# A change to a kernel

A Trainium2 kernel in Tile. Each change is traced through the code before it is run; then its result is given, and at the end why.

## The inputs

From the reference program:

~~~python
kernel_name = 'mk_gnn_resnorm_d1_gnn_r8_db2771'
_drawn_inputs = setup_inputs
def setup_inputs(seed: int=0):
    np.random.seed(seed)
    _w = jnp.asarray
    def _rec_inputs():
        import jax
        import jax.numpy as jnp
        _gk = jax.random.key(seed)
        x = -0.000202 + 1 * jax.random.normal(jax.random.fold_in(_gk, 1), (6250, 128), jnp.float32)
        _s = jax.random.randint(jax.random.fold_in(_gk, 2), (100000,), 0, 6250, jnp.int32)
        _d = jax.random.randint(jax.random.fold_in(_gk, 3), (100000,), 0, 6250, jnp.int32)
        _loop = jnp.arange(6250, dtype=jnp.int32)
        src = jnp.concatenate([_s, _d, _loop])
        dst = jnp.concatenate([_d, _s, _loop])
        _o = jnp.argsort(dst, stable=True)
        src = src[_o]
        dst = dst[_o]
        edge_attr_128 = -6.47781e-05 + 0.999943 * jax.random.normal(jax.random.fold_in(_gk, 11), (206250, 128), jnp.float32)
        return (x, src, dst, edge_attr_128)
    x, src, dst, edge_attr_128 = _rec_inputs()
    def _L0_gnn_setup():
        import jax, jax.numpy as jnp
        import numpy as np
        N_NODES = 6250
        N_EDGES = 200000
        DIM_H = 128
        N_HEADS = 8
        OUT_DIM = DIM_H // N_HEADS
        key = jax.random.key(seed)
        ks = jax.random.split(key, 7)
        scale = 1.0 / np.sqrt(DIM_H)
        return {'h': jax.random.normal(ks[0], (N_NODES, DIM_H), dtype=jnp.float32), 'edge_attr': jax.random.normal(ks[1], (N_EDGES, DIM_H), dtype=jnp.float32), 'WQ': jax.random.normal(ks[2], (DIM_H, DIM_H), dtype=jnp.float32) * scale, 'WK': jax.random.normal(ks[3], (DIM_H, DIM_H), dtype=jnp.float32) * scale, 'WV': jax.random.normal(ks[4], (DIM_H, DIM_H), dtype=jnp.float32) * scale, 'WE': jax.random.normal(ks[5], (DIM_H, DIM_H), dtype=jnp.float32) * scale, 'edge_index': jax.random.randint(ks[6], (2, N_EDGES), 0, N_NODES, dtype=jnp.int64)}
    _L0_gnn_all = _L0_gnn_setup()
    _L0_gnn_in = {k: v for k, v in _L0_gnn_all.items() if k in ('WQ', 'WK', 'WV', 'WE')}
    del _L0_gnn_all
    return {'x': x, 'src': src, 'dst': dst, 'edge_attr_128': edge_attr_128, 'L0_gnn_WQ': _L0_gnn_in['WQ'], 'L0_gnn_WK': _L0_gnn_in['WK'], 'L0_gnn_WV': _L0_gnn_in['WV'], 'L0_gnn_WE': _L0_gnn_in['WE']}
def setup_inputs(seed=0):
    import zlib
    import numpy as np
    out = dict(_drawn_inputs(seed))
    spreads = {}
    factors = {}
    for name, (base, spread) in spreads.items():
        noise = np.random.default_rng([zlib.crc32(name.encode()), seed]).standard_normal(out[name].shape)
        drawn = base * np.exp(spread * noise) if base else spread * noise
        out[name] = jnp.asarray(drawn.astype(out[name].dtype))
    for name, factor in factors.items():
        out[name] = (out[name] * factor).astype(out[name].dtype)
    return out
~~~

## The kernel

This version passes the check below.

~~~python
from contextlib import ExitStack
import concourse.bass as bass
import concourse.tile as tile
from concourse import mybir
from concourse.bass import ds
from concourse._compat import with_exitstack
F32 = mybir.dt.float32
I32 = mybir.dt.int32
BF16 = mybir.dt.bfloat16
U8 = mybir.dt.uint8
AF = mybir.ActivationFunctionType
ALU = mybir.AluOpType
AX = mybir.AxisListType
P = 128
N, E, D, H, DH = 6250, 206250, 128, 8, 16
NT = (E + P - 1) // P
EPAD = NT * P
B = 4
G = 4
HW = 64
HALF = 16
DRIFT = 24
LEFT, RIGHT = 1, 1
XC = LEFT + N + RIGHT
MW = D + H
CH = 8
GB = 13
XB = 12
LOCK = XB + 6
STEP = 3
GLEAD = 2
OHB = 3
TAIL = 8
NX = 7
LAST = NT - TAIL
QL = N // P
HEAD = 132
NG = (NT + G - 1) // G
AHEAD = 2
EB = 6
SLAG = 2
WT = 8
RC = 16
NJ = (NT + WT - 1) // WT
QW = 42
QP = 3
QROWS = QP * QW
QLOOK = 3
QREG = 16
COL0 = 26
COLP = (11,5)
COLN = 16
COLV = 70
COLL = 8
ROWB = 44
ROWR = 6
ROWN = 16
ROWL = 3
ROWW = 320
RING = 4096
MR = 3 * WT + 2
QR = 5
SUMS = 8
XT_AT = RING + P
NB = (N + P - 1) // P
def cut_batches():
    out, t = [], 0
    while t < NT:
        k = B
        if t >= NT - TAIL:
            k = 2 if NT - t > 3 else 1
        out.append(range(t, t + k))
        t += k
    return out
def column_tiles():
    batches = cut_batches()
    at = (COL0 + k * COLP[0] // COLP[1] for k in range(len(batches)))
    return [batches[b][-1] for b in at if b < len(batches) and batches[b][-1] < NT - TAIL - 4 * B]
def col_runs(v):
    n = len(column_tiles()) * (P - COLV, COLV)[v]
    return -(-n // (COLN * P))
def column_runs(srcT, v):
    import numpy as np
    cols = srcT.reshape(NT, P)[column_tiles()]
    cols = (cols[:, :P - COLV], cols[:, P - COLV:])[v].ravel()
    runs = np.zeros((col_runs(v) * P, COLN), cols.dtype)
    runs.ravel()[:len(cols)] = cols
    return np.ascontiguousarray(runs.reshape(col_runs(v), P, COLN).transpose(1, 0, 2).reshape(P, -1))
def row_tiles():
    batches = cut_batches()
    at = (ROWB + k * P // ROWR for k in range(len(batches)))
    return [batches[b][B - 2] for b in at if b < len(batches) and batches[b][-1] < NT - TAIL - 4 * B]
def row_runs():
    return -(-len(row_tiles()) * P // (ROWN * P))
def row_numbers(srcT):
    import numpy as np
    rows = srcT.reshape(NT, P)[row_tiles()].ravel()
    runs = np.zeros((row_runs() * P, ROWN), rows.dtype)
    runs.ravel()[:len(rows)] = rows
    return np.ascontiguousarray(runs.reshape(row_runs(), P, ROWN).transpose(1, 0, 2).reshape(P, -1))
def pair_of(t):
    return (t // (2 * G), t // G % 2) if t < LAST else (NT, 1)
def pair_start(k):
    return (2 * k * G * N + NT // 2) // NT - DRIFT
def window_start(t):
    k, half = pair_of(t)
    return QL * P + HW if k == NT else pair_start(k) + HALF * half
def q_built(j):
    return min(NB, (j * N // NJ + 3 * P - 1) // P)
@with_exitstack
def edge_attention(ctx: ExitStack, tc: tile.TileContext, x, xT, srcT, srcA, srcV, srcR, dstT, dstB, dst0, bnd, loB, onB, onQ, eaT,
                   wq, wkv, we, out, kv, qtab, qs, relD, relO):
    nc = tc.nc
    cp = ctx.enter_context(tc.tile_pool(name="const", bufs=1))
    xz = cp.tile([P, XC, 2], F32, name="xz")
    xT_sb = xz[:, :, 0]
    C0 = min(NT, HEAD)
    src_sb = [cp.tile([P, C0], I32, name="src0"), cp.tile([P, max(1, NT - C0)], I32, name="src1")]
    nc.sync.dma_start(src_sb[0], srcT[:, :C0])
    wkv_sb = cp.tile([D, 2 * D], F32, name="wkv_sb")
    nc.scalar.dma_start(wkv_sb, wkv)
    wq_sb = cp.tile([D, D], F32, name="wq_sb")
    we_sb = cp.tile([D, D], F32, name="we_sb")
    nc.scalar.dma_start(we_sb, we)
    nc.scalar.dma_start(wq_sb, wq)
    steps5 = cp.tile([MR, WT * HW], BF16, name="steps5")
    steps_q = cp.tile([QR, QROWS], BF16, name="steps_q")
    nc.sync.dma_start(steps_q, onQ)
    nc.sync.dma_start(steps5, onB)
    ones = cp.tile([P, 1], F32, name="ones")
    nc.vector.memset(ones, 1.0)
    minus = cp.tile([P, P], BF16, name="minus")
    iota_f = cp.tile([P, P], F32, name="iota_f")
    shift = cp.tile([P, 3 * P], F32, name="shift")
    ident = cp.tile([P, P], F32, name="ident")
    onehots = [cp.tile([P, 2, B, P], F32, name=f"onehot{i}") for i in range(OHB)]
    cnt_i = cp.tile([1, 1], I32, name="cnt_i")
    batches = cut_batches()
    nbat = len(batches)
    col_batches = [t // B for t in column_tiles()]
    row_batches = [t // B for t in row_tiles()]
    row_at = cp.tile([P, row_runs(), ROWN], I32, name="row_at")
    kv_flat = kv.rearrange("n f -> (n f)")
    col_at = [cp.tile([P, col_runs(v), COLN], I32, name=f"col_at{v}") for v in range(2)]
    def src_col(t):
        return src_sb[0][:, t:t + 1] if t < C0 else src_sb[1][:, t - C0:t - C0 + 1]
    with ExitStack() as fast:
        ip = fast.enter_context(tc.tile_pool(name="init", bufs=1))
        ep = fast.enter_context(tc.tile_pool(name="edges", bufs=EB))
        cuts = [XC * i // NX for i in range(NX + 1)]
        for i, (a, b) in enumerate(zip(cuts, cuts[1:])):
            st = ep.tile([P, CH * P], F32, name="ea")
            nc.sync.dma_start(st[:, :b - a], xT[:, a:b])
            if i % 2:
                nc.vector.tensor_copy(xT_sb[:, a:b], st[:, :b - a])
            else:
                nc.scalar.copy(xT_sb[:, a:b], st[:, :b - a])
        lo_sb = ip.tile([P, 2, 2], I32, name="lo_sb")
        nc.scalar.dma_start(lo_sb, loB.rearrange("(g p) h -> p g h", p=P))
        io_i = ip.tile([P, 3 * P], I32, name="io_i")
        nc.gpsimd.iota(io_i, pattern=[[1, 3 * P]], base=-P, channel_multiplier=-1)
        io2 = ip.tile([P, P], I32, name="io2")
        nc.gpsimd.iota(io2, pattern=[[1, P]], base=0, channel_multiplier=0)
        nc.vector.tensor_scalar(shift[:HW], io_i[:HW], 0, None, op0=ALU.is_equal)
        nc.vector.tensor_scalar(shift[HW:], io_i[HW:], HALF - HW, None, op0=ALU.is_equal)
        nc.vector.tensor_scalar(ident, io_i[:, P:2 * P], 0, None, op0=ALU.is_equal)
        nc.vector.tensor_scalar(minus, ident, -1.0, None, op0=ALU.mult)
        for h in range(2):
            for tl in onehots:
                nc.vector.memset(tl[:, h, :, HW - HW * h:P - HW * h], 0.0)
        nc.vector.tensor_copy(iota_f, io2)
        dB_sb = [ip.tile([P, WT * P], I32, name="dB_sb", bufs=1)]
        nc.scalar.dma_start(dB_sb[0][:min(P, NJ)], dstB[:min(P, NJ)])
        bnd_c = ip.tile([P, (NJ + P - 1) // P], I32, name="bnd_c")
        nc.scalar.dma_start(bnd_c, bnd[1:].rearrange("o (g p) -> p (o g)", p=P))
        starts = ip.tile([1, NJ], I32, name="starts")
        nc.scalar.dma_start(starts, dst0)
        bnd_r = ip.tile([1, NJ], I32, name="bnd_r")
        nc.scalar.dma_start(bnd_r, bnd[:1, :NJ])
        nc.vector.tensor_tensor(starts, starts, bnd_r, op=ALU.min)
        nc.vector.tensor_scalar(starts, starts, QP, None, op0=ALU.mult)
        third = ip.tile([P, 1], I32, name="third")
        nc.gpsimd.iota(third, pattern=[[0, 1]], base=0, channel_multiplier=21846)
        nc.vector.tensor_scalar(third, third, 16, None, op0=ALU.arith_shift_right)
        node = ip.tile([P, 1], F32, name="node")
        nc.vector.tensor_copy(node, third)
        cn = ip.tile([P, 16], F32, name="cn")
        nc.vector.memset(cn, 0.0)
        counts = []
        def count(rows, cl, vals, hi):
            nc.vector.tensor_scalar(cl, vals, 0.0, float(hi), op0=ALU.max, op1=ALU.min)
            nc.vector.tensor_tensor(cl, cl, vals, op=ALU.is_equal)
            nc.vector.tensor_reduce(cn[:rows, len(counts):len(counts) + 1], cl, axis=AX.X, op=ALU.add)
            counts.append(rows)
        def from_window(i):
            a, k = i * P, min(P, NJ - i * P)
            if i == len(dB_sb):
                dB_sb.append(ip.tile([P, WT * P], I32, name="dB_sb", bufs=1))
                nc.sync.dma_start(dB_sb[i][:k], dstB[a:a + k])
            yield
            d = dB_sb[i]
            w = ip.tile([P, 1], F32, name="wq0", bufs=2)
            nc.vector.tensor_tensor(w[:k], d[:k, :1], bnd_c[:k, i:i + 1], op=ALU.min)
            r = ip.tile([P, WT * P], BF16, name="relq", bufs=1)
            nc.vector.tensor_scalar(r[:k], d[:k], w[:k], None, op0=ALU.subtract)
            nc.sync.dma_start(relD[a:a + k, 0], r[:k])
            cl = ep.tile([P, CH * P], F32, name="ea")
            nc.vector.tensor_tensor(cl[:k], r[:k], r[:k], op=ALU.mult)
            r2 = ip.tile([P, WT * P], BF16, name="relq2", bufs=1)
            nc.scalar.copy(r2[:k], cl[:k])
            nc.sync.dma_start(relD[a:a + k, 1], r2[:k])
            yield
            v = ip.tile([P, WT * P], BF16, name="relv", bufs=1)
            nc.vector.tensor_tensor(v[:k], cl[:k], r2[:k], op=ALU.subtract)
            nc.sync.dma_start(relD[a:a + k, 2], v[:k])
            yield
            cl = ep.tile([P, CH * P], F32, name="ea")
            u = ip.tile([P, 2, WT * P], BF16, name="relo", bufs=1)
            nc.vector.tensor_tensor(u[:k, 0].rearrange("p (h e) -> p h e", h=2),
                                    d[:k].rearrange("p (h e) -> p h e", h=2),
                                    lo_sb[:k, i, :, None].to_broadcast([k, 2, WT * P // 2]), op=ALU.subtract)
            nc.sync.dma_start(relO[a:a + k, 0], u[:k, 0])
            nc.vector.tensor_tensor(cl[:k], u[:k, 0], u[:k, 0], op=ALU.mult)
            nc.scalar.copy(u[:k, 1], cl[:k])
            nc.sync.dma_start(relO[a:a + k, 1], u[:k, 1])
            yield
            v = ip.tile([P, WT * P], BF16, name="relv", bufs=1)
            nc.vector.tensor_tensor(v[:k], cl[:k], u[:k, 1], op=ALU.subtract)
            nc.sync.dma_start(relO[a:a + k, 2], v[:k])
            for rel, hi in ((r, QW - 1), (u[:, 0], HW - 1)):
                yield
                cl = ep.tile([P, CH * P], F32, name="ea")
                count(k, cl[:k], rel[:k], hi)
        def late_loads():
            if NT > C0:
                nc.sync.dma_start(src_sb[1], srcT[:, C0:])
        def count_inside():
            nc.vector.tensor_reduce(cn[:, :1], cn, axis=AX.X, op=ALU.add)
            pc = psT.tile([1, 1], F32, name="pc", tag="oT")
            nc.tensor.matmul(pc, cn[:, :1], ones, start=True, stop=True)
            nc.vector.tensor_copy(cnt_i, pc)
        gp = fast.enter_context(tc.tile_pool(name="gather", bufs=GB))
        wp = fast.enter_context(tc.tile_pool(name="work", bufs=3))
        rp = fast.enter_context(tc.tile_pool(name="rows", bufs=2))
        sp = fast.enter_context(tc.tile_pool(name="sums", bufs=7))
        psE = fast.enter_context(tc.tile_pool(name="psE", bufs=1, space=bass.MemoryType.PSUM))
        psQ = fast.enter_context(tc.tile_pool(name="psQ", bufs=1, space=bass.MemoryType.PSUM))
        psT = fast.enter_context(tc.tile_pool(name="psT", bufs=2, space=bass.MemoryType.PSUM))
        psA = fast.enter_context(tc.tile_pool(name="psA", bufs=2, space=bass.MemoryType.PSUM))
        psX = fast.enter_context(tc.tile_pool(name="psX", bufs=1, space=bass.MemoryType.PSUM))
        psM = fast.enter_context(tc.tile_pool(name="psM", bufs=1, space=bass.MemoryType.PSUM))
        rows5 = [cp.tile([MR, P], BF16, name=f"rows5{i}") for i in range(3)]
        for tl in rows5:
            nc.vector.memset(tl, 1.0)
        exp_p = psX.tile([P, B, H], F32, name="exp_p")
        def pair_bank(i, name, shape):
            pool, tag = ((psE, "eps"), (psT, "oT"), (psQ, "qps"), (psT, "oT"))[i % 4]
            return pool.tile(shape, F32, name=name, tag=tag)
        KB = 4
        def table(b0):
            st = ep.tile([P, CH * P], F32, name="ea").rearrange("p (k f) -> p k f", k=KB)
            blocks = range(b0, min(NB, b0 + KB))
            for b in blocks:
                n = min(P, N - b * P)
                ps = pair_bank(b, "kvacc", [P, 2 * D])
                made = nc.tensor.matmul(ps[:n], xT_sb[:, LEFT + b * P:LEFT + b * P + n], wkv_sb,
                                        start=True, stop=True)
                if b % 2:
                    nc.vector.tensor_copy(st[:n, b - b0, :], ps[:n])
                else:
                    nc.scalar.copy(st[:n, b - b0, :], ps[:n])
            full = [b for b in blocks if (b + 1) * P <= N]
            if full:
                nc.sync.dma_start(
                    kv[b0 * P:(b0 + len(full)) * P].rearrange("(b p) f -> p b f", p=P),
                    st[:, :len(full), :])
            if len(full) < len(blocks):
                b = blocks[-1]
                nc.sync.dma_start(kv[b * P:N], st[:N - b * P, b - b0, :])
                nc.sync.dma_start(kv[N:N + 1, :1], ones[:1])
            return made
        manual = []
        xbs, stores, norms, pending, ready, finished, loaded_x = {}, [], [], [], [], [], set()
        built, qwork, loaded, regs, rels = [], [], {}, [], {}
        def store_q(q, n, st):
            nc.sync.dma_start(qs[q * P * QP:(q * P + n) * QP].rearrange("(p s) f -> p s f", s=QP), st[:n])
            built.append(q)
        def q_parts(q):
            n = min(P, N - q * P)
            st = wp.tile([P, QP, D], BF16, name="qst", bufs=2)
            for i in range(QP):
                ps = psT.tile([P, D], F32, name="qrows", tag="oT")
                nc.tensor.matmul(ps[:n], xT_sb[:, LEFT + q * P:LEFT + q * P + n], wq_sb, start=True, stop=i == 0)
                for j in range(i):
                    nc.tensor.matmul(ps[:n], minus[:n, :n], st[:n, j, :], start=False, stop=j == i - 1)
                yield ps
                nc.scalar.copy(st[:n, i, :], ps[:n])
                if i < QP - 1:
                    yield ps
            store_q(q, n, st)
        def q_rows(q):
            n = min(P, N - q * P)
            ps = psT.tile([P, D], F32, name="qrows", tag="oT")
            nc.tensor.matmul(ps[:n], xT_sb[:, LEFT + q * P:LEFT + q * P + n], wq_sb, start=True, stop=True)
            yield ps
            st = wp.tile([P, QP, D], BF16, name="qst", bufs=2)
            r1 = wp.tile([P, D], F32, name="qr1", bufs=2)
            yield nc.vector.tensor_copy(st[:n, 0, :], ps[:n])
            yield nc.vector.tensor_tensor(r1[:n], ps[:n], st[:n, 0, :], op=ALU.subtract)
            yield nc.vector.tensor_copy(st[:n, 1, :], r1[:n])
            yield nc.vector.tensor_tensor(st[:n, 2, :], r1[:n], st[:n, 1, :], op=ALU.subtract)
            store_q(q, n, st)
        def build_q(until, now):
            while qwork or (now is not False and len(built) < until):
                if not qwork:
                    qwork.append((q_parts if manual else q_rows)(len(built)))
                if next(qwork[0], None) is None:
                    qwork.pop()
                if not now:
                    break
        def load_q(j):
            if j >= NJ or j in loaded:
                return
            if j % QREG == 0:
                regs[:] = nc.values_load_multi_w_load_instructions(
                    starts[0:1, j:min(NJ, j + QREG)], engines=(mybir.EngineType.SP,),
                    min_val=0, max_val=(N - QW) * QP,
                    skip_runtime_bounds_check_because="starts are bounded by bnd")[1]
            loaded[j] = wp.tile([QROWS, D], BF16, name="qw", bufs=QLOOK + 2)
            nc.sync.dma_start(loaded[j], qs[ds(regs[j % QREG], QROWS), :])
        rows_q = [cp.tile([QR, WT * P], BF16, name=f"rows_q{i}") for i in range(3)]
        for tl in rows_q:
            nc.vector.memset(tl, 1.0)
        def load_rel(c):
            if c < NJ and c not in rels:
                rels[c] = rows_q[c % 3]
                nc.sync.dma_start(rels[c][:3], relD[c])
        chunks, aggs, sums, st8, expanded = {}, {}, {}, {}, {}
        ohs, ohTs = {}, {}
        def load_chunk(c):
            if c in chunks or c * CH >= NT:
                return
            n = min(CH, NT - c * CH) * P
            tl = ep.tile([P, CH * P], F32, name="ea")
            nc.sync.dma_start(tl[:, :n], eaT[:, c * CH * P:c * CH * P + n])
            chunks[c] = tl
        def ea_tiles(t, n):
            load_chunk(t // CH)
            j = t % CH * P
            return chunks[t // CH][:, j:j + n * P]
        def lag(b):
            return max(STEP, 12 - (b - LOCK) // 32)
        col_tiles, xz_bytes = {}, xz.rearrange("p n z -> p (n z)").bitcast(U8)
        used = [0]
        copied, projected = [0, 0], []
        share = [P - COLV, COLV]
        ahead, read, at_hand = [[], []], [0, 0], [None, None]
        def addresses(v):
            while len(ahead[v]) < 2 and read[v] < len(col_batches) * share[v]:
                r = read[v] // COLN
                read[v] += COLN
                ahead[v].append(nc.values_load_multi_w_load_instructions(
                    col_at[v][r % P:r % P + 1, r // P],
                    engines=((mybir.EngineType.Activation, mybir.EngineType.DVE)[v],),
                    min_val=XT_AT + 8 * LEFT - 4, max_val=XT_AT + 8 * (LEFT + N - 1),
                    skip_runtime_bounds_check_because="edges name nodes")[1])
        def column(at, n, dt):
            at = at.with_bounds(min_val=XT_AT + 8 * LEFT - 4, max_val=XT_AT + 8 * (LEFT + N - 1),
                                guaranteed_mod_val=0, out_of_modulus=4)
            return xz_bytes[:, ds(at - XT_AT, n)].bitcast(dt)
        def due(b, v, part):
            n = int((b + part - 1 - COL0 + COLL) * COLP[1] * share[v] / COLP[0] + 1e-6) // (1 + v) * (1 + v)
            return min(n, len(col_batches) * share[v])
        def copy(v):
            c, (k, i) = copied[v] % COLN, divmod(copied[v], share[v])
            if c == 0:
                addresses(v)
                at_hand[v] = ahead[v].pop(0)
            copied[v] += 1 + v
            if k not in col_tiles:
                col_tiles[k] = wp.tile([P, P], F32, name="xcol", bufs=6)
            to, at = col_tiles[k], at_hand[v]
            if v:
                i += share[0]
                nc.vector.tensor_tensor(to.bitcast(I32)[:, i:i + 2], column(at[c], 8, I32),
                                        column(at[c + 1], 8, I32), op=ALU.bitwise_or)
            else:
                nc.scalar.copy(to[:, i:i + 1], column(at[c], 4, F32))
        def columns(b, part=1.0):
            while copied[0] < due(b, 0, part):
                copy(0)
        def run(b, part):
            left = due(b, 1, part) - copied[1]
            if left >= COLN // 2 or 0 < left == len(col_batches) * share[1] - copied[1]:
                for i in range(COLN // 2):
                    if i == COLN // 4:
                        yield
                    if copied[1] < len(col_batches) * share[1]:
                        copy(1)
        row_tile, row_done, row_reg = {}, [0], [None]
        row_total = len(row_batches) * P
        def load_single(b, part):
            due = min(int((b + part - ROWB + ROWL) * ROWR) + P, row_total)
            while row_done[0] < due:
                k, i = divmod(row_done[0], P)
                c = row_done[0] % ROWN
                if c == 0:
                    r = row_done[0] // ROWN
                    row_reg[0] = nc.values_load_multi_w_load_instructions(
                        row_at[r % P:r % P + 1, r // P], engines=(mybir.EngineType.SP,),
                        min_val=0, max_val=(N - 1) * 2 * D, skip_runtime_bounds_check_because="edges name nodes")[1]
                if k not in row_tile:
                    row_tile[k] = rp.tile([P, ROWW], F32, name="rowkv")
                nc.sync.dma_start(row_tile[k][i:i + 1, :2 * D + 1], kv_flat[ds(row_reg[0][c], 2 * D + 1)][None, :])
                row_done[0] += 1
        def place_rows(b):
            if b in row_batches:
                nc.scalar.copy(gathered[b][:, B - 2, :], row_tile.pop(row_batches.index(b))[:, :2 * D])
        def project_columns(b):
            if b not in col_batches:
                return
            g = gathered[b]
            k = col_batches.index(b)
            pk = psT.tile([P, 2 * D], F32, name="colkv", tag="oT")
            nc.tensor.matmul(pk, col_tiles.pop(k), wkv_sb, start=True, stop=True)
            projected.append((g, pk))
        def place_columns():
            while projected:
                g, pk = projected.pop()
                nc.scalar.copy(g[:, B - 1, :], pk)
        def gather(b, made=None):
            rows, f = (x, D) if b < XB else (kv[:N], 2 * D)
            g = gp.tile([P, B, 2 * D], F32, name="kvrows")
            for i, t in enumerate(batches[b]):
                if b in col_batches and i == B - 1 or b in row_batches and i == B - 2:
                    continue
                k = min(P, (E - t * P + 63) // 64 * 64)
                if k < P:
                    nc.vector.memset(g[k:, i, :], 0.0)
                ins = nc.gpsimd.indirect_dma_start(
                    out=g[:k, i, :f], out_offset=None, in_=rows,
                    in_offset=bass.IndirectOffsetOnAxis(ap=src_col(t)[:k], axis=0))
                if i == 0 and b >= LOCK:
                    made = expanded[b - lag(b)]
                if i == 0 and made is not None:
                    tc.add_manual_dep(ins.ins, made.ins.name,
                                      mybir.DependencyInfo(mybir.DependencyClass.Sync, mybir.DependencyReason.DATA),
                                      reason="gathers keep to TensorE's pace")
            return g
        def project(g, n):
            pt = psT.tile([P, B, P], F32, name="xtps", tag="oT")
            for i in range(n):
                nc.tensor.transpose(pt[:, i, :], g[:, i, :D], ident)
            xgT = wp.tile([P, B, P], F32, name="xgT", tag="kq", bufs=2)
            nc.scalar.copy(xgT[:, :n], pt[:, :n])
            for i in range(0, n, 2):
                k = min(2, n - i)
                pk = pair_bank(i // 2, "kvps", [P, 2, 2 * D])
                for j in range(k):
                    nc.tensor.matmul(pk[:, j, :], xgT[:, i + j, :], wkv_sb, start=True, stop=True)
                nc.scalar.copy(g[:, i:i + k, :], pk[:, :k, :])
        def pairs(b):
            return 2 if b % 2 == 0 and b + 1 < nbat and batches[b + 1][-1] < LAST else 1
        def load_rows(c):
            if c < NJ and c not in rows_in:
                rows_in.add(c)
                nc.sync.dma_start(rows5[c % 3][:3 * WT], relO[c].rearrange("r (t e) -> (r t) e", t=WT))
        marks, rows_in = {}, set()
        def stage_0(b):
            if b in ohs:
                return
            t0, n, k = batches[b][0], len(batches[b]), pairs(b)
            m = psT.tile([P, 2 * B, HW], F32, name="marks", tag="oT")
            n_ = n if k == 1 else 2 * B
            i0 = t0 % WT
            nc.tensor.matmul(m[:, :n_].rearrange("p t w -> p (t w)"), rows5[t0 // WT % 3],
                             steps5[:, i0 * HW:(i0 + n_) * HW], start=True, stop=True)
            oh = onehots[used[0] % OHB]
            used[0] += 1
            h = pair_of(t0)[1]
            for i in range(k):
                ohs[b + i] = oh[:, h + i]
            marks[b] = m, oh, h, n, k
        def mark(b):
            if b not in marks:
                return
            m, oh, h, n, k = marks.pop(b)
            base = oh[:, h, :n, HW * h:HW * h + HW]
            if k == 2:
                (p_, *dims) = [list(x) for x in base.ap]
                base = bass.AP(tensor=base.tensor, offset=base.offset, ap=[p_, [B * P + HW, 2], *dims])
                m = m.rearrange("p (k b) w -> p k b w", k=2)
            else:
                m = m[:, :n]
            nc.scalar.activation(base, m, AF.Relu)
        marks_t = {}
        def stage_0t(b):
            if b in marks_t or b in ohTs:
                return
            t0, n = batches[b][0], len(batches[b])
            m = psM.tile([QROWS, B * P], F32, name="marks_t")
            for i in range(0, n * P, WT * P - t0 % WT * P):
                e0 = (t0 * P + i) % (WT * P)
                w = min(n * P - i, WT * P - e0)
                nc.tensor.matmul(m[:, i:i + w], steps_q, rels[(t0 * P + i) // (WT * P)][:, e0:e0 + w], start=True, stop=True)
            marks_t[b] = m, n
        def mark_t(b):
            if b not in marks_t:
                return
            m, n = marks_t.pop(b)
            ohTs[b] = wp.tile([QROWS, B * P], BF16, name="onehotT", bufs=4)
            nc.scalar.activation(ohTs[b][:, :n * P], m[:, :n * P], AF.Relu)
        def stage_a(b, g):
            t0, n = batches[b][0], len(batches[b])
            if b < XB:
                project(g, n)
            ohT = ohTs.pop(b)
            pq = psQ.tile([P, B, D], F32, name="qps")
            for i in range(n):
                expanded[b] = nc.tensor.matmul(pq[:, i, :], ohT[:, i * P:i * P + P], loaded[t0 // WT],
                                               start=True, stop=True)
            pe = psE.tile([P, B, D], F32, name="eps")
            ea = ea_tiles(t0, n)
            for i in range(n):
                nc.tensor.matmul(pe[:, i, :], ea[:, i * P:i * P + P], we_sb, start=True, stop=True)
            st8[b] = [n, g, pq, pe]
        def products(b):
            n, g, pq, pe = st8[b]
            t0 = wp.tile([P, B, D], F32, name="kq", bufs=2)
            nc.vector.tensor_tensor(t0[:, :n], g[:, :n, :D], pq[:, :n], op=ALU.mult)
            yield
            nc.vector.tensor_tensor(t0[:, :n], t0[:, :n], pe[:, :n], op=ALU.mult)
            st8[b] = [n, g, t0]
        def scores(b):
            n, g, t0 = st8[b]
            sc = wp.tile([P, B, H], F32, name="sc")
            nc.vector.tensor_reduce(sc[:, :n], t0[:, :n].rearrange("p b (h d) -> p b h d", h=H),
                                    axis=AX.X, op=ALU.add)
            yield
            nc.vector.tensor_scalar(sc[:, :n], sc[:, :n], -20.0, 20.0, op0=ALU.max, op1=ALU.min)
            st8[b] = [n, g, sc]
        def weigh(b):
            n, g, sc = st8[b]
            nc.scalar.activation(exp_p[:, :n], sc[:, :n], AF.Exp, scale=0.25)
            m = wp.tile([P, B, MW], F32, name="msg")
            nc.scalar.activation(m[:, :n, D:], sc[:, :n], AF.Exp, scale=0.25)
            st8[b] = [n, g, m]
        def windows(q):
            return [(k, pair_start(k) - q * P) for k in range(min(NT, LAST + 2 * G - 1) // (2 * G))
                    if -HW - HALF < pair_start(k) - q * P < P]
        def add_windows(ps, q, first, stop):
            parts = windows(q)
            for i, (k, s) in enumerate(parts):
                nc.tensor.matmul(ps, shift[:, P - s:2 * P - s], sums[k // 2][:, k % 2],
                                 start=first and i == 0, stop=stop and i == len(parts) - 1)
        fins = {}
        def finish(q):
            ps = psT.tile([P, MW], F32, name="finps", tag="oT")
            add_windows(ps, q, True, True)
            if q % 2 == 0:
                fins[q] = sp.tile([P, 2, MW], F32, name="fin", bufs=2)
            fin = fins[q - q % 2]
            nc.scalar.copy(fin[:, q % 2], ps)
            if q % 2:
                q -= 1
                pending.append(layernorm(nc, sp, fins.pop(q), xbs.pop(q), out, q, 2, stores))
        def messages(b):
            n, g, m = st8[b]
            nc.vector.tensor_tensor(
                m[:, :n, :D].rearrange("p b (h d) -> p b h d", h=H),
                g[:, :n, D:].rearrange("p b (h d) -> p b h d", h=H),
                exp_p[:, :n, :, None].to_broadcast([P, n, H, DH]), op=ALU.mult)
        def stage_c(b):
            (n, g, m), oh = st8.pop(b), ohs.pop(b)
            for i in range(n):
                t = batches[b][i]
                k, half = pair_of(t)
                q = t * N // NT // P
                if q % 2 == 0 and q < NB and q not in loaded_x:
                    loaded_x.add(q)
                    xbs[q] = load_x(nc, sp, x, q, min(2, NB - q))
                final = k == NT
                u = k if final else k // 2
                first = u not in aggs
                if first:
                    aggs[u] = psA.tile([P, 2, MW], F32, name="agg")
                    if final:
                        add_windows(aggs[u][:, 0], QL, True, False)
                tail = k == NT if t == NT - 1 else pair_of(t + 1)[0] != k
                nc.tensor.matmul(aggs[u][:, 0 if final else k % 2], oh[:, i, :], m[:, i, :],
                                 start=not final and t % (2 * G) == 0, stop=tail)
                if tail and final:
                    norms.extend(late + pending)
                    late.clear()
                    pending.clear()
                    while norms:
                        fill()
                    norms.append(layernorm(nc, sp, aggs.pop(u)[:, :1], xbs.pop(QL), out, QL, 1, stores))
                elif tail and (k % 2 == 1 or t == LAST - 1):
                    sums[u] = sp.tile([P, 2, MW], F32, name="sum", bufs=SUMS)
                    nc.scalar.copy(sums[u][:, :k % 2 + 1], aggs.pop(u)[:, :k % 2 + 1])
                    while len(finished) < QL and all(v // 2 <= u for v, _ in windows(len(finished))):
                        ready.append(len(finished))
                        finished.append(u)
        gathered = {b: gather(b) for b in range(2)}
        for b0 in range(0, NB, KB):
            made = table(b0)
            if b0 < 4 * KB:
                a = XC * b0 // (4 * KB)
                nc.vector.memset(xz[:, a:XC * (b0 + KB) // (4 * KB), 1], 0.0)
            if b0 == 2 * KB:
                load_chunk(0)
            for b in range(len(gathered), min(XB, nbat)):
                if (b - 2 if b < 5 else b) * KB > b0:
                    break
                gathered[b] = gather(b, made=made)
        assert len(gathered) == min(XB, nbat)
        window = from_window(0)
        for _ in range(5):
            next(window)
        build_q(q_built(QLOOK + 2), True)
        nc.sync.dma_start(row_at, srcR.rearrange("p (r c) -> p r c", c=ROWN))
        nc.vector.tensor_scalar(row_at, row_at, 2 * D, None, op0=ALU.mult)
        for v in range(2):
            nc.sync.dma_start(col_at[v], (srcA, srcV)[v].rearrange("p (r c) -> p r c", c=COLN))
            nc.vector.tensor_scalar(col_at[v], col_at[v], 8, XT_AT + 8 * LEFT, op0=ALU.mult, op1=ALU.add)
        odd = col_at[1].rearrange("p r (c z) -> p (r c) z", z=2)[:, :, 1]
        nc.vector.tensor_scalar(odd, odd, 4, None, op0=ALU.subtract)
        load_rel(0)
        load_rel(1)
        load_rows(0)
        load_rows(1)
        for j in range(QLOOK):
            load_q(j)
        def fill(rows=True):
            if qwork and rows and not manual:
                build_q(0, False)
            elif norms and next(norms[0], None) is None:
                norms.pop(0)
        held, late = [], []
        for b in range(nbat + 4):
            on = b < nbat
            if b >= XB and not manual:
                manual.append(fast.enter_context(tc.manual_schedule()))
            held += [(b + SLAG, store) for store in stores]
            stores.clear()
            if held and (held[0][0] <= b or b >= nbat):
                held.pop(0)[1]()
            if b < nbat:
                load_chunk(batches[b][0] // CH + EB - 3)
                if batches[b][0] % WT == 0:
                    load_rows(batches[b][0] // WT + 1)
                    load_rel(batches[b][0] // WT + 2)
                load_q(batches[b][0] // WT + QLOOK)
                g = gathered.pop(b)
                if b == min(XB, nbat - 1):
                    late_loads()
                if b in (12, 13):
                    next(window, None)
                if b == 14:
                    for _ in window:
                        pass
                    window = from_window(1) if NJ > P else iter(())
                    next(window, None)
                if b >= 20 and b % 4 == 0:
                    next(window, None)
                if b == 0:
                    for u in range(min(2, nbat)):
                        stage_0t(u)
                        mark_t(u)
                stage_a(b, g)
                if b + GLEAD < nbat and b + GLEAD not in gathered:
                    gathered[b + GLEAD] = gather(b + GLEAD)
            norms.extend(late)
            late[:] = pending
            pending.clear()
            if b >= nbat:
                norms.extend(late)
                late.clear()
            made = products(b - 1) if 0 <= b - 1 < nbat else iter(())
            summed = scores(b - 2) if 0 <= b - 2 < nbat else iter(())
            if on and b >= XB:
                load_single(b, 0.5)
            next(made, None)
            for _ in run(b, 0.5) if on else ():
                fill(False)
            fill(False)
            next(made, None)
            next(summed, None)
            for _ in run(b, 1.0) if on else ():
                fill()
            fill()
            fill()
            next(summed, None)
            if 0 <= b - 3 < nbat:
                messages(b - 3)
            place_columns()
            if manual:
                build_q(0, False)
            if 0 <= b - 1 < nbat:
                stage_0(b - 1)
            if b + 2 < nbat:
                stage_0t(b + 2)
            mark(b - 1)
            if b + 2 < nbat:
                mark_t(b + 2)
            if 0 <= b - 2 < nbat:
                weigh(b - 2)
            if b < nbat:
                columns(b)
            for _ in range(len(ready) if b >= nbat - 2 else 1):
                if ready:
                    finish(ready.pop(0))
            if b == min(60, nbat):
                count_inside()
            if 0 <= b - 3 < nbat:
                stage_c(b - 3)
            if b < nbat:
                load_single(b, 1.0)
                project_columns(b + GLEAD)
                place_rows(b + GLEAD)
                build_q(q_built(min(NJ - 1, batches[b][0] // WT + QLOOK + 2)), True)
                if manual:
                    build_q(q_built(min(NJ - 1, batches[min(nbat - 1, b + 6)][0] // WT + QLOOK + 2)), None)
                elif not qwork and len(built) < q_built(
                        min(NJ - 1, batches[min(nbat - 1, b + 3)][0] // WT + QLOOK + 2)):
                    qwork.append(q_rows(len(built)))
                    next(qwork[0])
            if b == min(80, nbat + 1):
                inside = nc.values_load(cnt_i[0:1, 0:1], min_val=0, max_val=2 * EPAD,
                                        skip_runtime_bounds_check_because="two counts of EPAD edges")
        assert not ready and len(finished) == QL
        norms.extend(late + pending)
        while norms:
            fill()
        for store in [f for _, f in held] + stores:
            store()
    with tc.If(inside != 2 * E):
        any_order(tc, x, xT_sb, srcT, dstT, eaT, wq_sb, we_sb, iota_f, out, kv, qtab)
@with_exitstack
def any_order(ctx, tc, x, xT_sb, srcT, dstT, eaT, wq_sb, we_sb, iota_f, out, kv, qtab):
    nc = tc.nc
    ap = ctx.enter_context(tc.tile_pool(name="any", bufs=1))
    lp = ctx.enter_context(tc.tile_pool(name="anyl", bufs=2))
    ps1 = ctx.enter_context(tc.tile_pool(name="anyps", bufs=2, space=bass.MemoryType.PSUM))
    for b in range(NB):
        n = min(P, N - b * P)
        ps = ps1.tile([P, D], F32, name="qtps")
        nc.tensor.matmul(ps[:n], xT_sb[:, LEFT + b * P:LEFT + b * P + n], wq_sb, start=True, stop=True)
        st = lp.tile([P, D], F32, name="qts")
        nc.scalar.copy(st[:n], ps[:n])
        nc.sync.dma_start(qtab[b * P:b * P + n], st[:n])
    acc = ap.tile([P, NB, MW], F32, name="acc")
    nc.vector.memset(acc, 0.0)
    with tc.For_i(0, NT, 1) as t:
        ea = lp.tile([P, P], F32, name="aea")
        nc.sync.dma_start(ea, eaT[:, ds(t * P, P)])
        si = lp.tile([P, 1], I32, name="asi")
        nc.sync.dma_start(si, srcT[:, ds(t, 1)])
        di = lp.tile([P, 1], I32, name="adi")
        nc.sync.dma_start(di, dstT[:, ds(t, 1)])
        df = lp.tile([P, 1], F32, name="adf")
        nc.vector.tensor_copy(df, di)
        qi = lp.tile([P, 1], I32, name="aqi")
        nc.vector.tensor_scalar(qi, df, 0.0, None, op0=ALU.max)
        g = lp.tile([P, 2 * D], F32, name="ag")
        nc.gpsimd.indirect_dma_start(out=g[:], out_offset=None, in_=kv,
                                     in_offset=bass.IndirectOffsetOnAxis(ap=si[:, 0:1], axis=0))
        gq = lp.tile([P, D], F32, name="agq")
        nc.gpsimd.indirect_dma_start(out=gq[:], out_offset=None, in_=qtab,
                                     in_offset=bass.IndirectOffsetOnAxis(ap=qi[:, 0:1], axis=0))
        pe = ps1.tile([P, D], F32, name="aeps")
        nc.tensor.matmul(pe, ea, we_sb, start=True, stop=True)
        nc.vector.tensor_tensor(gq, gq, g[:, :D], op=ALU.mult)
        nc.vector.tensor_tensor(gq, gq, pe, op=ALU.mult)
        sc = lp.tile([P, H], F32, name="asc")
        nc.vector.tensor_reduce(sc, gq.rearrange("p (h d) -> p h d", h=H), axis=AX.X, op=ALU.add)
        nc.vector.tensor_scalar(sc, sc, -20.0, 20.0, op0=ALU.max, op1=ALU.min)
        m = lp.tile([P, MW], F32, name="amsg")
        nc.scalar.activation(m[:, D:], sc, AF.Exp, scale=0.25)
        nc.vector.tensor_tensor(m[:, :D].rearrange("p (h d) -> p h d", h=H),
                                g[:, D:].rearrange("p (h d) -> p h d", h=H),
                                m[:, D:, None].to_broadcast([P, H, DH]), op=ALU.mult)
        dq = lp.tile([P, NB], F32, name="adq")
        nc.vector.tensor_scalar(dq, iota_f[:, :NB], -float(P), df, op0=ALU.mult, op1=ALU.add)
        oh = lp.tile([P, NB, P], F32, name="aoh", bufs=1)
        nc.vector.tensor_tensor(oh, iota_f[:, None, :].to_broadcast([P, NB, P]),
                                dq[:, :, None].to_broadcast([P, NB, P]), op=ALU.is_equal)
        for b0 in range(0, NB, 3):
            k = min(3, NB - b0)
            pa = ps1.tile([P, 3, MW], F32, name="aagg")
            for b in range(k):
                nc.tensor.matmul(pa[:, b, :], oh[:, b0 + b, :], m, start=True, stop=True)
            nc.vector.tensor_tensor(acc[:, b0:b0 + k, :], acc[:, b0:b0 + k, :], pa[:, :k, :], op=ALU.add)
    for b in range(NB):
        stores = []
        for _ in layernorm(nc, lp, acc[:, b:b + 1, :], load_x(nc, lp, x, b, 1), out, b, 1, stores):
            pass
        stores[0]()
def load_x(nc, sp, x, q, k):
    n = min(P, N - q * P)
    xb = sp.tile([P, k, D], F32, name="xb", bufs=2)
    nc.sync.dma_start(xb[:n], x[q * P:q * P + (k - 1) * P + n].rearrange("(b p) f -> p b f", p=n))
    return xb
def layernorm(nc, sp, agg, xb, out, q, k, stores):
    n = min(P, N - q * P)
    def new(name, *w):
        return sp.tile([P, k, *w], F32, name=name, bufs=2)
    rz, h, st, mv, v, y, vh, w = (new(*a) for a in (
        ("rz", H), ("h", D), ("st", 6), ("mv", 2), ("v", 1), ("y", 1), ("vh", 1), ("w", 1)))
    vec = nc.vector
    yield vec.tensor_scalar(rz[:n], agg[:n, :, D:], 1e-6, None, op0=ALU.add)
    yield vec.reciprocal(rz[:n], rz[:n])
    yield vec.tensor_tensor(h[:n].rearrange("p b (h d) -> p b h d", h=H),
                            agg[:n, :, :D].rearrange("p b (h d) -> p b h d", h=H),
                            rz[:n, :, :, None].to_broadcast([n, k, H, DH]), op=ALU.mult)
    yield vec.tensor_tensor(h[:n], h[:n], xb[:n], op=ALU.add)
    for i in range(k):
        yield vec.bn_stats(st[:n, i], h[:n, i])
    for i in range(k):
        yield vec.bn_aggr(mv[:n, i], st[:n, i])
    yield vec.tensor_scalar(v[:n], mv[:n, :, 1:2], 1e-5, None, op0=ALU.add)
    yield vec.tensor_scalar(y[:n].bitcast(I32), v[:n].bitcast(I32), -0.5, float(0x5F3759DF),
                            op0=ALU.mult, op1=ALU.add)
    yield vec.tensor_scalar(vh[:n], v[:n], -0.5, None, op0=ALU.mult)
    for _ in range(3):
        yield vec.tensor_tensor(w[:n], y[:n], y[:n], op=ALU.mult)
        yield vec.tensor_tensor(w[:n], w[:n], vh[:n], op=ALU.mult)
        yield vec.scalar_tensor_tensor(y[:n], w[:n], 1.5, y[:n], op0=ALU.add, op1=ALU.mult)
    for i in range(k):
        yield vec.tensor_scalar(h[:n, i], h[:n, i], mv[:n, i, 0:1], y[:n, i], op0=ALU.subtract, op1=ALU.mult)
    stores.append(lambda: nc.sync.dma_start(
        out[q * P:q * P + (k - 1) * P + n].rearrange("(b p) f -> p b f", p=n), h[:n]))
def on_rows():
    import ml_dtypes
    import numpy as np
    j = np.arange(HW, dtype=np.float32)
    c = 1 - j * j
    hi = c.astype(ml_dtypes.bfloat16)
    rows = np.zeros((3 * WT + 2, WT, HW), ml_dtypes.bfloat16)
    for t in range(WT):
        rows[t, t], rows[WT + t, t], rows[2 * WT + t, t] = 2 * j, -1, -1
    rows[3 * WT], rows[3 * WT + 1] = hi, c - hi.astype(np.float32)
    return rows.reshape(-1, WT * HW)
def on_rows_q():
    import ml_dtypes
    import numpy as np
    j = (np.arange(QROWS) // QP).astype(np.float32)
    c = 1 - j * j
    hi = c.astype(ml_dtypes.bfloat16)
    return np.stack([2 * j, -np.ones_like(j), -np.ones_like(j), hi.astype(np.float32),
                     c - hi.astype(np.float32)]).astype(ml_dtypes.bfloat16)
def kernel(x, src, dst, edge_attr_128, L0_gnn_WQ, L0_gnn_WK, L0_gnn_WV, L0_gnn_WE):
    import numpy as np
    import concourse.bacc as bacc
    from concourse.bass_utils import run_bass_kernel_spmd
    x = np.ascontiguousarray(x)
    src, dst, ea = np.asarray(src), np.asarray(dst), np.asarray(edge_attr_128)
    xT = np.zeros((D, XC), x.dtype)
    xT[:, LEFT:LEFT + N] = x.T
    srcT = np.zeros(EPAD, src.dtype)
    srcT[:E] = src
    dstT = np.full(EPAD, -1, dst.dtype)
    dstT[:E] = dst
    eaT = np.zeros((D, EPAD), ea.dtype)
    eaT[:, :E] = ea.T
    arrays = {
        "x": x,
        "xT": xT,
        "srcT": np.ascontiguousarray(srcT.reshape(NT, P).T),
        "srcA": column_runs(srcT, 0),
        "srcV": column_runs(srcT, 1),
        "srcR": row_numbers(srcT),
        "dstT": np.ascontiguousarray(dstT.reshape(NT, P).T),
        "dstB": np.concatenate([dstT, np.full(NJ * WT * P - EPAD, -1, dst.dtype)]).reshape(NJ, WT * P),
        "dst0": np.ascontiguousarray(dstT[None, ::WT * P]),
        "bnd": np.broadcast_to(
            np.array([min(N, P * q_built(j)) - QW for j in range((NJ + P - 1) // P * P)], np.int32),
            (2, (NJ + P - 1) // P * P)).copy(),
        "loB": np.array([window_start(min(g, NG - 1) * G) for g in range((NJ + P - 1) // P * P * 2)],
                        np.int32).reshape(-1, 2),
        "onB": on_rows(),
        "onQ": on_rows_q(),
        "eaT": eaT,
        "wq": np.ascontiguousarray(L0_gnn_WQ),
        "wkv": np.ascontiguousarray(np.concatenate([np.asarray(L0_gnn_WK), np.asarray(L0_gnn_WV)], 1)),
        "we": np.ascontiguousarray(L0_gnn_WE),
    }
    nc = bacc.Bacc("TRN2", target_bir_lowering=False, num_devices=1, dynamic_dma_scratch_size=RING)
    args = {k: nc.dram_tensor(k, a.shape, mybir.dt.from_np(a.dtype), kind="ExternalInput").ap()
            for k, a in arrays.items()}
    args["out"] = nc.dram_tensor("out", (N, D), F32, kind="ExternalOutput").ap()
    args["kv"] = nc.dram_tensor("kv", (N + 1, 2 * D), F32, kind="Internal").ap()
    args["qs"] = nc.dram_tensor("qs", (N * QP, D), BF16, kind="Internal").ap()
    args["relO"] = nc.dram_tensor("relO", (NJ, 3, WT * P), BF16, kind="Internal").ap()
    args["relD"] = nc.dram_tensor("relD", (NJ, 3, WT * P), BF16, kind="Internal").ap()
    args["qtab"] = nc.dram_tensor("qtab", (N, D), F32, kind="Internal").ap()
    with tile.TileContext(nc) as tc:
        edge_attention(tc, **args)
    r = run_bass_kernel_spmd(nc, [arrays], core_ids=[0])
    return r.results[0]["out"]
~~~

## The check

Each version is built for the chip and then run in the instruction-level simulator with its race detector on. The run must end, and the outputs must be finite and agree with the reference within bounds. A version can fail by a data race, a semaphore race, a deadlock, NaN or inf, wrong values, a read of memory that it has not written, or a refusal by the build. The simulator fills memory that was never written with NaN and refuses most reads of bytes that still belong to an earlier tile. Tile gives a tile its slot at its first write; tiles of one tag take their slots in the order in which the code first writes them, while other ready work may be reordered; a deadlock over slots is found when the kernel is built. The race detector takes semaphore waits and drains, with what follows from them, as order. Queue order serves between TensorE's matmuls and transposes, except in the row-tile case below; on another engine it does not order a compute instruction's write after an earlier compute instruction's read, whatever the distance. It also counts as data races, when nothing orders them, two engines on one PSUM bank and 32-partition quadrant, reads included; two matmuls from different row tiles of one tiling mode into one bank and quadrant; and two Pool instructions in which different Q7 cores both read or both write the same 16 partitions, the cores being counted from each operand's start partition. A wait on an engine's compute instruction covers its earlier compute instructions. Most reads of SBUF or PSUM bytes last written under another tensor's name are refused, padding included.

## Change 1, to the kernel above

~~~diff
--- before.py
+++ after.py
@@ -48,9 +48,9 @@
 QLOOK = 3
 QREG = 16
 COL0 = 26
-COLP = (11,5)
+COLP = (2, 1)
 COLN = 16
-COLV = 70
+COLV = 76
 COLL = 8
 ROWB = 44
 ROWR = 6
@@ -694,6 +694,8 @@
             next(summed, None)
             if 0 <= b - 3 < nbat:
                 messages(b - 3)
+            for _ in run(b, 1.0) if on else ():
+                fill()
             place_columns()
             if manual:
                 build_q(0, False)
~~~

### Trace

1. The hunks, in order.
 - `COLP = (2, 1)`, formerly (11,5): column batches every 2 instead of 2.2. Touches `column_tiles`, `col_runs`, `due`, `srcA`/`srcV`, and which gathers are skipped.
 - `COLV = 76`, formerly 70: `share` becomes [52, 76]. Touches the split of the `xcol` tiles and the `col_at` shapes.
 - A third `run(b, 1.0)` with `fill()` after `messages(b - 3)`: more VectorE copies from `xz` into `xcol`, and more layernorm steps.

2. Which tiles? NT = 1612. The filter 4b+3 < 1588 gives b ≤ 396, so the batches are 26, 28, ..., 396: 186 tiles. `t // B` returns the batch index. Row batches (44, 65, 86, ...) use slot B-2 and columns use B-1, so no slot is shared. Slot 0 is always gathered, so the `i == 0` manual dependency survives.

3. Do the number arrays fit? v=0: 186*52 = 9672, `col_runs` = 5. v=1: 186*76 = 14136, `col_runs` = 7. Host arrays and `col_at` call the same functions, so the shapes agree. The last row group is partly zero padding, and after scaling a zero is still inside the bounds of `column`.

4. Does the pair trick survive the new share? VectorE reads 8 bytes at an even entry (value, zero) and, through `odd` minus 4, (zero, value) at the next; the OR gives both columns. This needs even offsets. 76 is even and 16 is even, so a pair crosses neither a tile nor a register group. The destination starts at 52+i, with i at most 74, so it ends at column 128. ScalarE covers 0..51. All 128 columns are written once.

5. Is every column tile complete when `project_columns(b + GLEAD)` pops it? Tile k is projected at b = 24+2k. ScalarE: `due` = (6+2k)*26 = 52(k+3), above 52(k+1), and `columns` loops until met. VectorE: `due` = 76(k+3) against a need of 76(k+1). Demand is 38 per trip.

6. Can `run` keep up? Each call makes 8 pair copies, 16 columns. Two calls give 32, below 38; three give 48.
 - b=18: `due` is -20, then 0; nothing.
 - b=19: 18 due, copies to 16; 38 due, to 32; third call has 6 left, below 8.
 - b=20: 56 due, to 48; 76 due, to 64; third call has 12 left, to 80.
 - Middle trips: the shortfall stays under 8, and overshoot is at most 8.
 - End: `0 < left == total - copied` finishes the remainder, and the inner test stops at 14136.
The two-tile margin absorbs all of this.

7. `xcol` has `bufs=6`. At b=24+2k tiles k..k+2 are live, plus k+3 opened by an overshoot: 4. A reused slot belongs to a tile whose projection matmul was written earlier, so the wait points backwards.

8. Registers: `addresses` runs at c == 0, holds two groups and pops one. A third call consumes groups sooner but holds no more.

9. `psT` tag `oT` has two slots. Now `pk` is always allocated at an even b and read by `place_columns` at b+1. Between them only one `qrows` generator may be held. The new `fill()` cannot call `build_q` under `manual`. `marks` and `finps` come after `place_columns`. Column batches of both parities occurred with the 2.2 spacing, so an even b is no new overlap.

10. Does the extra `fill` push layernorm into a slot cycle? A pair norm has about 22 yields and appears roughly every 16 batches. Finishing a little sooner puts its store earlier (`SLAG` 2), well before the `h` slot two norms on. Before b=19 the new loop yields nothing; after the last column, and for b ≥ nbat, nothing either, so the tail is untouched.

11. Are the new copies ordered? They read `xz`, written during setup, and write `xcol` columns disjoint from ScalarE's; the later matmul depends on both through tile tracking. Both SBUF inputs start at partition 0, so the two-quadrant VectorE hazard in the Trainium skill's VectorE page does not arise.

12. Space: `col_at[1]` grows from 384 to 448 bytes. It is allocated after `xz`, whose fixed address `XT_AT` does not move. A tally of the pools reaches about 223,250 bytes with the ring, against 229,376; 64 bytes fit.

13. Weighing: the riskiest access is the VectorE copy stream meeting `col_tiles.pop(k)`, closed by three runs of 16 against 38 and by `COLL = 8`. No fault was found; the forecast is a pass.

Verdict before the run: it passes the check (chance of passing: 88 in 100).

### Result

The version passed the check. It also gave the right result on a Trainium2 chip.

## Why change 1 passed

A near version read memory that it had not written, or went out of bounds:

~~~text
RuntimeError: Attempt to read data for sbuf tensor xcol_6501 (id: 386) accessed memory that's potentially conflicting with
  - xcol_3722 (line 381, id: 298)
~~~

From that version to this one:

~~~diff
--- before.py
+++ after.py
@@ -695,4 +695,6 @@
             if 0 <= b - 3 < nbat:
                 messages(b - 3)
+            for _ in run(b, 1.0) if on else ():
+                fill()
             place_columns()
             if manual:
~~~

The weak point is the handover at `col_tiles.pop(k)`. `copy(1)` must have written VectorE's 76 columns of tile k before `project_columns` reads all 128. The rule comes from the code. `due(b, 1, 1.0)` rises by 38 columns per batch, but one `run` call makes at most `COLN // 2` pair copies, 16 columns, and has no catch-up loop like the one in `columns`. Two calls give 32; the added `for _ in run(b, 1.0)` makes the ceiling 48, so the count stays within 8 of `due`. `due` itself is two tiles ahead because of `COLL = 8`.

The near version lacks exactly that call. Copying starts at b=19, so at b=24+2k it has 32(6+2k) = 192+64k columns against a need of 76(k+1). Tile 9 still works (768 against 760). Tile 10, projected at b=44, has 832 against 836, so its last four columns are unwritten.

Its `xcol` slot, one of six, then still holds an earlier tile's bytes there. That is the message: a read of `xcol_6501` meets bytes of `xcol_3722`. That the reader is the `colkv` matmul of tile 10 is likely; the message names neither. No tile dependency could help, since the missing copies were issued too late. The original kernel needed 70/2.2, about 31.8 per batch, just under 32.

The trace in hindsight. The forecast was right, and step 6 decided it: two calls give 32, below 38, and three give 48. Step 5 set the matching need of 76(k+1). One number in step 6 is false: "b=18: `due` is -20, then 0". At part 0.5 the product is -19, `int` of -19 + 1e-6 gives -18, and `// 2 * 2` keeps -18. Nothing is copied in either case. Step 12 gives "about 223,250 bytes" without its terms, so it rests on an unshown sum; the successful build settles that the space suffices. The simulator pass and the correct chip result also settle the doubts over `oT` slots, `xcol` reuse and the layernorm pace in steps 7, 9 and 10 for this version.

To carry over. When a change raises how much capped per-iteration work is due, compare the cap times the number of calls with the new demand, then find the first iteration at which the accumulated shortfall exhausts the lead before the consumer.
